# A change to a kernel

A Trainium2 kernel in raw Bass. Each change is traced through the code before it is run; then its result is given, and at the end why.

## The inputs

The reference program's inputs, by name, type and shape:

~~~text
x: float32 [4, 512, 512]
ctx_2048: float32 [4, 512, 512]
mask_BxS2_bk0: bool [4, 512]
L0_attn_in_proj_w: float32 [2320, 512]
L0_attn_out_proj_w: float32 [512, 1024]
L0_attn_D: float32 [16]
L0_attn_dt_bias: float32 [16]
L0_attn_A_log: float32 [16]
L0_attn_bnorm_w: float32 [128]
L0_attn_cnorm_w: float32 [128]
L0_attn_ln_w: float32 [512]
L0_attn_ln_b: float32 [512]
L0_ffn_W_r: float32 [512, 1]
L0_ffn_b_r: float32 [1]
L0_ffn_W1: float32 [512, 2048]
L0_ffn_b1: float32 [2048]
L0_ffn_W2: float32 [2048, 512]
L0_ffn_b2: float32 [512]
L0_ffn_position_ids: int32 [4, 1024]
L0_ffn_cache_position: int32 [1024]
L1_attn_weight_qkv: float32 [768, 512]
L1_attn_weight_proj: float32 [512, 512]
L1_ffn_w1: float32 [1408, 512]
L1_ffn_w2: float32 [512, 1408]
L1_ffn_w3: float32 [1408, 512]
~~~

## The kernel

This version passes the check below. Parts that the changes do not touch are left out, as marked.

~~~python
from contextlib import ExitStack
import numpy as np
import concourse.bass as bass
from concourse import mybir
F32 = mybir.dt.float32
F32R = mybir.dt.float32r
BF16 = mybir.dt.bfloat16
U32 = mybir.dt.uint32
U8 = mybir.dt.uint8
ALU = mybir.AluOpType
ACT = mybir.ActivationFunctionType
AX = mybir.AxisListType
# ... lines 13 to 15 left out
P = 128
BATCH, SEQ, D = 4, 512, 512
NT = BATCH * SEQ // P
TPB = SEQ // P
KD = D // P
EPS = 1e-5
DI, DS, NH, HD = 1024, 128, 16, 64
DPROJ = 2 * DI + 2 * DS + NH
HG = 4
NG = NH // HG
SLOTS = 128
# ... lines 27 to 29 left out
AH, AKV, AHD = 16, 4, 32
# ... lines 31 to 41 left out
        self.engine, self.sig, self.seen = engine, sig, {}
    def wait_ge(self, name, count):
        if self.seen.get(name, 0) < count:
            self.engine.wait_ge(self.sig(name), count)
            self.seen[name] = count
# ... lines 47 to 52 left out
class Banks:
    def __init__(self, banks):
        self.banks, self.turn, self.n, self.of, self.let_go = banks, list(range(len(banks))), 0, {}, {}
    def claim(self, w, key, name, count):
        at = self.turn[self.n % len(self.turn)]
        self.n += 1
        if at in self.let_go:
            w.wait_ge(*self.let_go[at])
        self.let_go[at] = (name, count)
        self.of[key] = self.banks[at]
        return self.banks[at]
    def use(self, turn):
        self.turn, self.n = turn, 0
class Region:
    def __init__(self, nc, start, end):
        self.nc, self.at, self.end = nc, start, end
    def room(self, shape, dt):
        size = SIZE[dt]
        for extent in shape[1:]:
            size *= extent
        return -(-size // 32) * 32
    def one(self, name, shape, dt=F32):
        at, self.at = self.at, self.at + self.room(shape, dt)
        assert self.at <= self.end, (name, self.at, self.end)
        return self.nc.alloc_sbuf_tensor_at(name, list(shape), dt, offset=at)
    def ring(self, name, count, shape, dt=F32):
        return [self.one(f"{name}_{n}", shape, dt) for n in range(count)]
def decoder_kernel(nc, x_in, ctx_in, ctxT_in, mask_in, win_in, wout_in, d_in, dtb_in, alog_in, bw_in, cw_in,
                   lnw_in, lnb_in, wr_in, br_in, w1_in, b1_in, w2_in, b2_in, wqkv_in, wproj_in,
                   f1_in, f2_in, f3_in, out):
    with ExitStack() as top:
        signals = {}
        def sig(name):
            if name not in signals:
                signals[name] = top.enter_context(nc.semaphore(name))
            return signals[name]
        banks = Banks([top.enter_context(nc.psum_tensor(f"bank{i}", [P, 512], F32)) for i in range(8)])
        top_end = nc.sbuf_usable_end // 32 * 32
# ... lines 91 to 93 left out
        mhalf = fixed.one("mhalf", [P, 8])
        ph = Region(nc, fixed.at, top_end)
        win_hi, win_lo = (ph.one(n, [P, KD, DPROJ], F32R) for n in ("win_hi", "win_lo"))
        win_end = ph.at
        wout_hi, wout_lo = (ph.one(n, [P, DI // P, D], F32R) for n in ("wout_hi", "wout_lo"))
        lnw, lnb = ph.one("lnw", [P, KD]), ph.one("lnb", [P, KD])
        bw, cw, bcw = (ph.one(n, [P, 1]) for n in ("bw", "cw", "bcw"))
        dvec, dtb, nega = (ph.one(n, [P, NH]) for n in ("dvec", "dtb", "nega"))
# ... lines 102 to 104 left out
        a_mv = ph.ring("a_mv", 2, [P, TPB, 2])
        a_rs = ph.ring("a_rs", 2, [P, 6, TPB])
        un = ph.one("un", [P, D])
# ... lines 108 to 110 left out
        dt = ph.ring("dt", 2, [P, 4, NH])
        dth = ph.ring("dth", 2, [P, NH], F32R)
# ... lines 113 to 134 stand in the diff
            return ap.rearrange("p (h d) -> p h d", d=HD)
        def order_of(m):
            b, c = divmod(m, TPB)
            return 3 * b + c - 1, 3 * b + c
        rt = Region(nc, fixed.at, top_end)
        gathered_hi, gathered_lo = (rt.one(n, [P, KD, BATCH * SLOTS], F32R) for n in ("gathered_hi", "gathered_lo"))
        place_start = rt.at
        place = rt.ring("place", BATCH, [P, SEQ])
# ... lines 143 to 157 left out
        ph = Region(nc, rt.at, qtmp_start)
# ... lines 159 to 162 left out
        before = ph.one("before", [P, P])
        count = ph.one("count", [P, SLOTS])
# ... lines 165 to 173 left out
        wrow, spare = ph.one("wrow", [P, SEQ]), ph.one("spare", [P, SEQ])
# ... lines 175 to 178 left out
        ph = Region(nc, fin.at, qtmp_start)
# ... lines 180 to 206 left out
        at = spread("at", 1, [P, 3, BATCH * AH])[0]
# ... lines 208 to 248 left out
        def tensor_program(e):
# ... lines 250 to 260 left out
            def turn_un(i):
                bank = banks.claim(w, ("un", i), "uT_hi", i + 1)
                w.wait_ge("consts", 2)
                w.wait_ge("u_ready", i + 1)
                turn(bank, un, KD, ident).then_inc(sig("u_turned"), 1)
            def project(i, n):
                a, b = cuts[n]
                let_go = [("bc_scaled", i + 1), ("xs_ready", 2 * i + 1), ("xs_ready", 2 * i + 2),
                          ("z_ready", 2 * i + 1), ("z_ready", 2 * i + 2)][n]
                bank = banks.claim(w, ("proj", i, n), *let_go)
                w.wait_ge("win_lo", n + 1)
                w.wait_ge("uT_lo", i + 1)
                hi, lo = a_uT_hi[i % 2], a_uT_lo[i % 2]
                product(bank[:, 0:b - a], [pair for k in range(KD) for pair in thrice(
                    hi[:, k, :], lo[:, k, :], win_hi[:, k, a:b], win_lo[:, k, a:b])]).then_inc(sig("projected"), 1)
            def turn_bc(m):
                bank = banks.claim(w, ("bcT", m), "bcT_ready", m + 1)
                w.wait_ge("bc_scaled", m + 1)
                turn(bank, bc[m % 2], 2, ident).then_inc(sig("bc_turned"), 1)
# ... lines 280 to 286 stand in the diff
                e.matmul(bank[:, 2 * NH:3 * NH], ones[:], da, start=True, stop=True).then_inc(sig("sums_done"), 1)
            def pair(m):
                bank = banks.claim(w, ("pair", m), "cb_ready", m + 1)
                w.wait_ge("bcT_ready", m + 1)
                e.matmul(bank[:, 0:P], cb[:], cT[:], start=True, stop=True).then_inc(sig("pair_done"), 1)
# ... lines 292 to 298 stand in the diff
                    n = (2 * G + k) % 4
                    made = product(bank[:, k * 2 * P:(k + 1) * 2 * P],
                                   [(beyond_r[:], half[n][:].rearrange("p a b -> p (a b)")) for half in (da_hi, da_lo)])
# ... lines 302 to 311 left out
            def y_product(m, n):
                bank = banks.claim(w, ("y", m, n), "y_added", 2 * m + n + 1)
                w.wait_ge("xs_ready", 2 * m + 2)
                for j in range(NH // 2):
                    h = n * NH // 2 + j
                    w.wait_ge("w_ready", NG * m + h // HG + 1)
# ... lines 318 to 320 left out
            def state_product(m):
                if m % TPB == TPB - 1:
                    return
                _, si = order_of(m)
                for n in range(2):
                    bank = banks.claim(w, ("state", m, n), "state_ready", 2 * si + n + 1)
                    w.wait_ge("xs_weighted", si + 1)
                    e.matmul(bank[:], bc[m % 2][:, 0:DS], xs[m % 2][:, n * 512:(n + 1) * 512],
                             start=True, stop=True).then_inc(sig("state_done"), 1)
# ... lines 330 to 333 left out
            def mix_out(k):
                bank = banks.claim(w, ("out", k), "x_mixed", k + 1)
                w.wait_ge("win_lo", NP)
                w.wait_ge("yT_lo", 2 * k + 2)
                product(bank[:], [pair for c in range(DI // P) for pair in thrice(
# ... lines 339 to 347 stand in the diff
                    turn_bc(m)
                    sums(m)
                    decay(m, 0)
                if i + 1 < NT:
                    turn_un(i + 1)
# ... lines 353 to 358 stand in the diff
                if new:
                    project(i, 1)
                    project(i, 2)
                if mix:
# ... lines 363 to 370 left out
                if mix:
                    decay(m, 3)
                if new:
                    project(i, 4)
                if mix:
                    off_product(m, 1)
# ... lines 377 to 384 stand in the diff
                turn(bank, b_u[i % 2], KD, ident).then_inc(sig("u_turned"), 1)
            def scores(i):
                b = i // TPB
                bank = banks.claim(w, ("scores", i), "masked", i + 1)
# ... lines 389 to 397 left out
            def recall(i):
                b = i // TPB
                bank = banks.claim(w, ("read", i), "x_recalled", i + 1)
                w.wait_ge("pT_ready", i + 1)
                w.wait_ge(f"ctx_loaded_{b % 2}", 16 * (b // 2 + 1))
                t = pT[i % 2]
# ... lines 404 to 410 stand in the diff
                                       ident[:])
                made.then_inc(sig("route_turn"), 1)
            def positions(b):
                bank = banks.claim(w, ("pos", b), "route_step", 10 * b + 6)
# ... lines 415 to 419 left out
            def gather(b):
                bank = banks.claim(w, ("rows", b), "gathered_lo", b + 1)
                w.wait_ge("picked", b + 1)
                for k in range(KD):
                    made = product(bank[:, k * P:(k + 1) * P],
# ... lines 425 to 431 stand in the diff
                    turn_p(i - 2)
# ... lines 433 to 444 left out
            accs = [banks.claim(w, ("acc", b), "blk_ready", b + 1) for b in range(BATCH)]
# ... lines 446 to 452 stand in the diff
                for k in range(KD):
                    cols = slice(k * P, (k + 1) * P)
                    pairs += thrice(hi[:, cols], lo[:, cols], gathered_hi[:, k, :], gathered_lo[:, k, :])
# ... lines 456 to 513 left out
            def turn_bf16(key, src, n, ready, let_go, turned):
                for part, a in enumerate(range(0, n, 8)):
# ... lines 516 to 518 left out
                    half = bank[:].bitcast(BF16)
# ... lines 520 to 541 left out
            for n in range(NT + 5):
# ... lines 543 to 565 left out
                if n < NT:
# ... lines 567 to 584 stand in the diff
                                ALU.subtract, ALU.mult).then_inc(sig("u_ready"), 1)
            def low_uT(i):
                w.wait_ge("uT_hi", i + 1)
                e.tensor_tensor(a_uT_lo[i % 2][:].rearrange("p k n -> p (k n)"), un[:],
                                a_uT_hi[i % 2][:].bitcast(F32).rearrange("p k n -> p (k n)"),
                                ALU.subtract).then_inc(sig("uT_lo"), 1)
            def low_piece(n):
                w.wait_ge("win_hi", n + 1)
                hi, lo, _, _ = todo[n]
                e.tensor_tensor(lo, piece_view(n), hi.bitcast(F32), ALU.subtract).then_inc(sig("win_lo"), 1)
            def dt_raw(i):
# ... lines 596 to 603 stand in the diff
            def scale_bc(i):
                bank = banks.of["proj", i, 0]
                w.wait_ge("bc_rms", 2 * i + 2)
                for n in range(2):
# ... lines 608 to 625 stand in the diff
                if m % TPB:
# ... lines 627 to 630 left out
                w.wait_ge("mixer_consts", 2)
                e.tensor_scalar(cT[:], bank[:, P:2 * P], bcw[:], None, ALU.mult).then_inc(sig("bcT_ready"), 1)
            def mask_pair(m):
                w.wait_ge("consts", 6)
                w.wait_ge("pair_done", m + 1)
# ... lines 636 to 642 stand in the diff
                    h = q * HG + k * HG // 2
                    made = e.tensor_tensor(
                        da_hi[(2 * G + k) % 4][:], upto[:].unsqueeze(1).broadcast_to([P, HG // 2, P]),
                        dth[m % 2][:, h:h + HG // 2].bitcast(F32).unsqueeze(2).broadcast_to([P, HG // 2, P]),
                        ALU.mult)
                made.then_inc(sig("da_hi"), 1)
# ... lines 649 to 654 left out
            def scale_off(m, n):
# ... lines 656 to 658 left out
                half = NH // 2
# ... lines 660 to 678 left out
            def gate_z(i, n):
                part = zs[i % 2][:, n * 512:(n + 1) * 512]
                w.wait_ge("z_tanh", 2 * i + n + 1)
                e.scalar_tensor_tensor(out=part, in0=part, scalar=1.0, in1=banks.of["proj", i, 3 + n][:],
                                       op0=ALU.add, op1=ALU.mult).then_inc(sig("z_ready"), 1)
# ... lines 684 to 692 left out
            def add_state(m):
                b, c = divmod(m, TPB)
                if c == TPB - 1:
                    return
                _, si = order_of(m)
                for n in range(2):
                    bank, part = banks.of["state", m, n], state[:, n * 512:(n + 1) * 512]
                    w.wait_ge("state_done", 2 * si + n + 1)
                    if c:
                        w.wait_ge("state_decayed", 2 * b + c)
                        e.tensor_tensor(part, part, bank[:], ALU.add).then_inc(sig("state_ready"), 1)
                    else:
                        if b:
                            w.wait_ge("off_done", 6 * b)
                        e.tensor_copy(part, bank[:]).then_inc(sig("state_ready"), 1)
            def low_yT(k, n):
                cols = slice(n * 512, (n + 1) * 512)
                w.wait_ge("yT_hi", 2 * k + n + 1)
                e.tensor_tensor(yT_lo[:, cols], banks.of["yT", k, n][:], yT_hi[:, cols].bitcast(F32),
                                ALU.subtract).then_inc(sig("yT_lo"), 1)
            def add_mixed(k):
                w.wait_ge("x_scaled", k + 1)
                w.wait_ge("out_done", k + 1)
                e.scalar_tensor_tensor(out=x[k][:], in0=banks.of["out", k][:], scalar=0.5, in1=x[k][:],
# ... lines 717 to 749 stand in the diff
                    spread_hi(m, 2)
                    weigh_pair(m, 1)
                    spread_hi(m, 3)
                if old:
                    low_yT(k, 0)
                if mix:
# ... lines 756 to 788 stand in the diff
                    w.wait_ge(done, n)
                e.tensor_scalar(tmp.bitcast(U32), val.bitcast(U32), 0x7F800000, None, ALU.bitwise_and).then_inc(
                    sig("vector_step"), 1)
                w.wait_ge("vector_step", own.next())
                e.tensor_scalar(tmp, tmp, 2.0 ** -6, 1.5 * 2.0 ** 20, ALU.max, ALU.mult).then_inc(
                    sig("vector_step"), 1)
                w.wait_ge("vector_step", own.next())
                e.tensor_tensor(val, val, tmp, ALU.add).then_inc(sig("vector_step"), 1)
                w.wait_ge("vector_step", own.next())
                e.tensor_tensor(val, val, tmp, ALU.subtract).then_inc(sig(done), 1)
# ... lines 799 to 830 left out
                e.scalar_tensor_tensor(out=x[i][:], in0=banks.of["read", i][:], scalar=sm[i % 3][:, 5:6], in1=x[i][:],
                                       op0=ALU.mult, op1=ALU.add).then_inc(sig("x_recalled"), 1)
# ... lines 833 to 835 left out
            def weigh(i):
# ... lines 837 to 843 left out
                w.wait_ge("small_loaded", 176)
                w.wait_ge("vector_step", own.next())
                e.tensor_tensor_reduce(spare[:], u, wr[:], 1.0, 0.0, ALU.mult, ALU.add,
                                       r[:, 2, c:c + 1]).then_inc(sig("vector_step"), 1)
                dotted.append(own.next())
            def weights_done(b):
                wc = route[b][:, 2, :]
                w.wait_ge("vector_step", dotted[TPB * b + TPB - 1])
# ... lines 852 to 858 stand in the diff
                    made = e.tensor_scalar(spare[:], wrow[:], wc[:, c:c + 1], None, ALU.is_ge, ALU.add,
# ... lines 860 to 867 left out
                for c in range(1, TPB):
                    w.wait_ge("route_step", 10 * b + 1 + c)
                    e.tensor_tensor(acc[:, c:c + 1], acc[:, c - 1:c], sel[:, c - 1:c], ALU.add).then_inc(
                        sig("route_step"), 1)
            def pick_slots(b):
                r = route[b]
                mean, rstd, sel, acc, pos = (r[:, n, :] for n in (0, 1, 4, 5, 6))
# ... lines 875 to 878 left out
                e.tensor_scalar(pos, pos, -1.0, None, ALU.add).then_inc(sig("route_step"), 1)
# ... lines 880 to 886 left out
                e.tensor_scalar(acc, sel, -1.0, 1.0, ALU.mult, ALU.add).then_inc(sig("route_step"), 1)
# ... lines 888 to 890 left out
                e.scalar_tensor_tensor(out=mean, in0=mean, scalar=-1.0, in1=rstd, op0=ALU.mult,
                                       op1=ALU.mult).then_inc(sig("route_step"), 1)
                w.wait_ge("route_step", 10 * b + 10)
# ... lines 894 to 900 stand in the diff
                flat = wq[:, b].rearrange("p k n -> p (k n)")
# ... lines 902 to 970 left out
            def ternary_done(n):
                w.wait_ge("vector_step", own.next())
                dst = (f1, f3, f2)[n][:].rearrange("p a b -> p (a b)")
# ... lines 974 to 1018 left out
            def attend_softmax(n):
                s = n % BATCH
                raw, low, expd = (at[:, k, 0:(s + 1) * AH] for k in range(3))
# ... lines 1022 to 1035 left out
            def attend_weights(n):
                s = n % BATCH
                raw, low, expd = (at[:, k, 0:(s + 1) * AH] for k in range(3))
# ... lines 1039 to 1179 left out
                    for k in range(4 * n + 4, 4 * n + 8):
                        add_routed(k)
# ... lines 1182 to 1192 stand in the diff
            def high_uT(i):
                bank = banks.of["un", i]
                w.wait_ge("small_loaded", 112)
                w.wait_ge("u_turned", i + 1)
                if i >= 2:
                    w.wait_ge("projected", 5 * (i - 1))
                for k in range(KD):
                    for dst in (a_uT_hi[i % 2][:, k, :], un[:, k * P:(k + 1) * P]):
                        made = e.activation(dst, bank[:, k * P:(k + 1) * P], ACT.Identity, bias=lnb[:, k:k + 1],
                                            scale=lnw[:, k:k + 1])
                made.then_inc(sig("uT_hi"), 1)
            def square_bc(i):
                bank = banks.of["proj", i, 0]
                w.wait_ge("projected", 5 * i + 1)
                if i >= 2:
                    w.wait_ge("bc_scaled", i - 1)
                    w.wait_ge("bc_turned", i - 1)
                    w.wait_ge("state_done", 2 * state_count(i - 2))
                for n in range(2):
                    made = e.activation(bc[i % 2][:, n * DS:(n + 1) * DS], bank[:, n * DS:(n + 1) * DS], ACT.Square,
                                        accum_out=sq[i % 2][:, n:n + 1])
# ... lines 1214 to 1220 stand in the diff
                w.wait_ge("dt_log", 3 * i + 2)
                e.activation(lg, lg, ACT.Ln, bias=1.0).then_inc(sig("dt_log"), 1)
            def keep_xs(i, n):
                w.wait_ge("projected", 5 * i + 2 + n)
                if i >= 2:
                    w.wait_ge("y_done", 2 * (i - 2) + 2)
                    w.wait_ge("y_skip", i - 1)
                    w.wait_ge("state_done", 2 * state_count(i - 2))
                e.activation(xs[i % 2][:, n * 512:(n + 1) * 512], banks.of["proj", i, 1 + n][:], ACT.Copy).then_inc(
                    sig("xs_ready"), 1)
            def tanh_z(i, n):
                w.wait_ge("projected", 5 * i + 4 + n)
                if i >= 2:
                    w.wait_ge("y_gated", 2 * (i - 2) + 2)
                e.activation(zs[i % 2][:, n * 512:(n + 1) * 512], banks.of["proj", i, 3 + n][:], ACT.Tanh,
                             scale=0.5).then_inc(sig("z_tanh"), 1)
            def exp_sums(m):
                w.wait_ge("sums_done", m + 1)
                if m >= 2:
                    w.wait_ge("state_decayed", decay_count(m - 2))
                    w.wait_ge("off_scaled", 2 * off_count(m - 2))
                    w.wait_ge("xs_weighted", state_count(m - 2))
                e.activation(ex[m % 2][:].rearrange("p a h -> p (a h)"), banks.of["sums", m][:, 0:3 * NH],
                             ACT.Exp).then_inc(sig("ex_ready"), 1)
            def exp_decay(m, q):
                G = NG * m + q
# ... lines 1247 to 1295 stand in the diff
                    exp_decay(m, 2)
                if new:
                    tanh_z(i, 0)
                if mix:
                    exp_decay(m, 3)
# ... lines 1301 to 1304 left out
            def keep_uT(i):
# ... lines 1306 to 1308 left out
                e.activation(b_uT[i % 2][:], banks.of["u", i][:], ACT.Copy).then_inc(sig("uT_hi"), 1)
# ... lines 1310 to 1314 left out
            def keep_pT(i):
# ... lines 1316 to 1318 left out
                e.activation(pT[i % 2][:], banks.of["p", i][:], ACT.Copy).then_inc(sig("pT_ready"), 1)
            def keep_row(b):
# ... lines 1321 to 1335 stand in the diff
                    keep_pT(i - 2)
# ... lines 1337 to 1352 left out
            def high_half(m, f):
# ... lines 1354 to 1356 left out
                e.activation(half_hi[m][f % 2][:], wchunk[m][f % WCHUNKS][:], ACT.Copy).then_inc(
                    sig(f"half_hi_{m}"), 1)
            def gelu(f):
                w.wait_ge("small_loaded", 176)
# ... lines 1361 to 1367 left out
                e.activation(hT_hi[f % 2][:], c_h[f % 2][:], ACT.Copy).then_inc(sig("hT_hi"), 1)
            def keep_x(i):
                b, c = divmod(i, TPB)
                w.wait_ge("kept_ready", b + 1)
# ... lines 1372 to 1378 stand in the diff
            high_half(1, 0)
# ... lines 1380 to 1391 left out
            e.activation(wqkv_hi[:], wqkv[:], ACT.Copy).then_inc(sig("wqkv_hi"), 1)
# ... lines 1393 to 1405 left out
            def exp_keys(n):
                low, expd = (at[:, k, 0:(n % BATCH + 1) * AH] for k in (1, 2))
# ... lines 1408 to 1455 left out
        def gpsimd_program(e):
            w = Waits(e, sig)
            def diagonal(ap, start, op, pattern, slope, fill, name, n):
                e.memset(ap, start).then_inc(sig(name), 1)
# ... lines 1460 to 1470 stand in the diff
                e.tensor_scalar(r1, var, EPS, 1.0, ALU.add, ALU.mult).then_inc(sig("stat_step"), 1)
                w.wait_ge("stat_step", n + 1)
                e.tensor_tensor(r1, r1, half, ALU.pow).then_inc(sig("stat_step"), 1)
                w.wait_ge("stat_step", n + 2)
                e.tensor_tensor(tmp, r1, r1, ALU.mult).then_inc(sig("stat_step"), 1)
                w.wait_ge("stat_step", n + 3)
                e.tensor_tensor(tmp, tmp, var, ALU.mult).then_inc(sig("stat_step"), 1)
                w.wait_ge("stat_step", n + 4)
                e.tensor_scalar(r2, tmp, EPS, 1.0, ALU.add, ALU.mult).then_inc(sig("stat_step"), 1)
                w.wait_ge("stat_step", n + 5)
                e.tensor_tensor(r2, r2, half, ALU.pow).then_inc(sig("stat_step"), 1)
                w.wait_ge("stat_step", n + 6)
                e.tensor_tensor(rr, r1, r2, ALU.mult).then_inc(sig("stat_step"), 1)
                e.tensor_scalar(gain, r1, 1.0, 1.0, ALU.add, ALU.mult).then_inc(sig("stat_step"), 1)
                e.tensor_tensor(shift, mean, r1, ALU.mult).then_inc(sig("stat_step"), 1)
                w.wait_ge("stat_step", n + 9)
                e.tensor_scalar(shift, shift, -1.0, 1.0, ALU.mult, ALU.mult).then_inc(sig("stat_step"), 1)
            def root_bc(i):
                s = sq[i % 2]
                w.wait_ge("bc_squared", i + 1)
# ... lines 1491 to 1499 stand in the diff
                    h = q * HG + k * HG // 2
                    made = e.tensor_tensor(
                        da_lo[(2 * G + k) % 4][:], upto[:].unsqueeze(1).broadcast_to([P, HG // 2, P]),
                        dt[m % 2][:, 3, h:h + HG // 2].unsqueeze(2).broadcast_to([P, HG // 2, P]), ALU.mult)
                made.then_inc(sig("da_lo"), 1)
            def skip_y(m):
                w.wait_ge("xs_ready", 2 * m + 2)
# ... lines 1507 to 1513 stand in the diff
                if m % TPB == 0:
# ... lines 1515 to 1519 left out
                e.tensor_tensor(y[m % 2][:, cols], y[m % 2][:, cols], off[:], ALU.add).then_inc(sig("y_off"), 1)
# ... lines 1521 to 1530 left out
            e.memset(mhalf[:], -0.5).then_inc(sig("consts"), 1)
            diagonal(upto[:], 1.0, ALU.is_ge, 1, -1, 0.0, "consts", 4)
# ... lines 1533 to 1541 stand in the diff
                if new:
# ... lines 1543 to 1556 stand in the diff
                e.tensor_scalar(mv[:, 2:3], mv[:, 1:2], EPS, 1.0, ALU.add, ALU.mult).then_inc(sig(name), 1)
                w.wait_ge(name, 2 * n + 1)
                e.tensor_tensor(mv[:, 2:3], mv[:, 2:3], mhalf[:, 0:1], ALU.pow).then_inc(sig(name), 1)
            def hide_masked(b):
# ... lines 1561 to 1563 left out
                e.tensor_scalar(hide[b % 2][:], mk[b % 2][:], -1.0, 1e30, ALU.add, ALU.mult).then_inc(
# ... lines 1565 to 1684 left out
                    attend_last(a)
# ... lines 1686 to 1697 stand in the diff
                else:
# ... lines 1699 to 1703 left out
                e.dma_start(mk[b % 2][:], mask_in[b:b + 1, :].broadcast_to([P, SEQ])).then_inc(
# ... lines 1705 to 1708 left out
            def load_chunk(f):
                for m, src in enumerate((w1_in, w2_in)):
                    if f >= WCHUNKS:
                        w.wait_ge(f"half_lo_{m}", f - WCHUNKS + 1)
                    e.dma_start(wchunk[m][f % WCHUNKS][:], src[:, f, :]).then_inc(
                        sig(f"wchunk{m}_{f % WCHUNKS}"), 16)
            def load_stage(n):
# ... lines 1716 to 1734 stand in the diff
            e.dma_start(wr[:], wr_in.broadcast_to([P, D])).then_inc(sig("small_loaded"), 16)
            e.dma_start(br[:], br_in.broadcast_to([P, 1])).then_inc(sig("small_loaded"), 16)
            load_memory(1)
            e.dma_start(b1[:], b1_in).then_inc(sig("small_loaded"), 16)
            e.dma_start(b2[:], b2_in.broadcast_to([P, D])).then_inc(sig("small_loaded"), 16)
# ... lines 1740 to 1765 left out
def kernel(**inputs):
# ... lines 1767 to 1803 left out
    for n, a in laid.items():
        a = np.ascontiguousarray(a)
        arrays[n + "_in"] = a
        args.append(nc.dram_tensor(n + "_in", a.shape, mybir.dt.from_np(a.dtype), kind="ExternalInput").ap())
# ... lines 1808 to 1811 left out
~~~

## The check

Each version is built for the chip and then run in the instruction-level simulator with its race detector on. The run must end, and the outputs must be finite and agree with the reference within bounds. A version can fail by a data race, a semaphore race, a deadlock, NaN or inf, wrong values, a read of memory that it has not written, or a refusal by the build. The simulator fills memory that was never written with NaN and refuses most reads of bytes that still belong to an earlier tile. The race detector takes semaphore waits and drains, with what follows from them, as order. Queue order serves between TensorE's matmuls and transposes, except in the row-tile case below; on another engine it does not order a compute instruction's write after an earlier compute instruction's read, whatever the distance. It also counts as data races, when nothing orders them, two engines on one PSUM bank and 32-partition quadrant, reads included; two matmuls from different row tiles of one tiling mode into one bank and quadrant; and two Pool instructions in which different Q7 cores both read or both write the same 16 partitions, the cores being counted from each operand's start partition. A wait on an engine's compute instruction covers its earlier compute instructions. Most reads of SBUF or PSUM bytes last written under another tensor's name are refused, padding included.

## Change 1, to the kernel above

~~~diff
--- before.py
+++ after.py
@@ -113,22 +113,29 @@
         cb, cT = ph.one("cb", [P, P]), ph.one("cT", [P, P])
         xs, zs = ph.ring("xs", 2, [P, DI]), ph.ring("zs", 2, [P, DI])
         ex = ph.ring("ex", 2, [P, 3, NH])
+        land_at = [ph.at]
         da_hi, da_lo = (ph.ring(n, 4, [P, HG // 2, P], F32R) for n in ("da_hi", "da_lo"))
-        pieces_at = [ph.at]
+        land_at.append(ph.at)
         wgt = ph.ring("wgt", NG, [P, HG, P])
-        pieces_at.append(ph.at)
+        land_at.append(ph.at)
         y = ph.ring("y", 2, [P, DI])
+        land_at.append(ph.at)
+        yT_hi, yT_lo = ph.one("yT_hi", [P, DI], F32R), ph.one("yT_lo", [P, DI], F32R)
         off = ph.one("off", [P, 512])
-        yT_hi, yT_lo = ph.one("yT_hi", [P, DI], F32R), ph.one("yT_lo", [P, DI], F32R)
         state = ph.one("state", [P, DI])
-        piece = [Region(nc, at, top_end).one(f"piece_{n}", [P, KD * 512]) for n, at in enumerate(pieces_at)]
+        land = [Region(nc, at, top_end).one(f"land_{n}", [P, KD * 512]) for n, at in enumerate(land_at)]
         cuts = [(2 * DI, DPROJ), (DI, DI + 512), (DI + 512, 2 * DI), (0, 512), (512, DI)]
         todo = [(win_hi[:, :, a:b], win_lo[:, :, a:b], win_in[:, :, a:b], b - a) for a, b in cuts]
         todo += [(wout_hi[:, a:a + KD, :], wout_lo[:, a:a + KD, :], wout_in[:, a:a + KD, :], D)
                  for a in range(0, DI // P, KD)]
         NP = len(todo)
+        lands = [0, 1, 2, 3, 0, 2, 3]
+        rounds = [lands[:n].count(lands[n]) for n in range(NP)]
+        groups = [(0, 0, 1), (0, 1, TPB)] + [(b, 0, TPB) for b in range(1, BATCH)]
+        def group_of(i):
+            return min(i, 1) if i < TPB else i // TPB + 1
         def piece_view(n):
-            return piece[n % 2][:, 0:KD * todo[n][3]].rearrange("p (k n) -> p k n", k=KD)
+            return land[lands[n]][:, 0:KD * todo[n][3]].rearrange("p (k n) -> p k n", k=KD)
         def heads(ap, a, b):
             return ap[:, a:b].unsqueeze(2).broadcast_to([P, b - a, HD])
         def by_head(ap):
@@ -280,7 +287,7 @@
             def sums(m):
                 bank = banks.claim(w, ("sums", m), "ex_ready", m + 1)
                 w.wait_ge("consts", 8)
-                w.wait_ge("dt_step", 5 * m + 5)
+                w.wait_ge("dt_step", 6 * m + 6)
                 da = dt[m % 2][:, 2, :]
                 e.matmul(bank[:, 0:NH], upto[:], da, start=True, stop=True)
                 e.matmul(bank[:, NH:2 * NH], beyond[:], da, start=True, stop=True)
@@ -292,7 +299,7 @@
             def decay(m, q):
                 G = NG * m + q
                 bank = banks.claim(w, ("decay", G), "decay_exp", G + 1)
-                w.wait_ge("mixer_consts", 3)
+                w.wait_ge("mixer_consts", 1)
                 w.wait_ge("da_hi", G + 1)
                 w.wait_ge("da_lo", G + 1)
                 for k in range(2):
@@ -339,9 +346,15 @@
                     yT_hi[:, c * P:(c + 1) * P], yT_lo[:, c * P:(c + 1) * P], wout_hi[:, c, :],
                     wout_lo[:, c, :])]).then_inc(sig("out_done"), 1)
             turn_un(0)
-            for i in range(NT + 2):
+            project(0, 0)
+            project(0, 1)
+            project(0, 2)
+            turn_un(1)
+            project(0, 3)
+            project(0, 4)
+            for i in range(1, NT + 2):
                 m, k = i - 1, i - 2
-                new, mix, old = i < NT, 0 <= m < NT, 0 <= k
+                new, mix, old = i < NT, m < NT, 0 <= k
                 if new:
                     project(i, 0)
                 if mix:
@@ -353,6 +366,7 @@
                 if mix:
                     pair(m)
                 if old:
+                    state_product(m - 1)
                     turn_y(k, 0)
                 if mix:
                     decay(m, 1)
@@ -377,8 +391,6 @@
                     y_product(m, 1)
                 if old:
                     mix_out(k)
-                if mix:
-                    state_product(m)
             def turn_u(i):
                 bank = banks.claim(w, ("u", i), "uT_hi", NT + i + 1)
                 w.wait_ge("u_ready", NT + i + 1)
@@ -404,7 +416,7 @@
                 product(bank[:], [(t[:, k * P:(k + 1) * P], ctx[b % 2][:, k, :]) for k in range(TPB)]).then_inc(
                     sig("recalled"), 1)
             def spread_weights(b):
-                bank = banks.claim(w, ("row", b), "row_ready", b + 1)
+                bank = banks.claim(w, ("row", b), "route_kept", 3 * b + 1)
                 w.wait_ge("weighed", b + 1)
                 for c in range(TPB):
                     made = e.transpose(bank[:, c * P:(c + 1) * P], route[b][:, 2, c:c + 1].broadcast_to([P, P]),
@@ -425,7 +437,7 @@
                                    [(u3[b % 2][:, c, k * P:(k + 1) * P], pick[:, c, :]) for c in range(TPB)])
                 made.then_inc(sig("route_turn"), 1)
             def turn_pick(b):
-                bank = banks.claim(w, ("place", b), "placed", b + 1)
+                bank = banks.claim(w, ("place", b), "route_kept", 3 * b + 3)
                 turn(bank, pick[:].rearrange("p c s -> p (c s)"), TPB, ident).then_inc(sig("route_turn"), 1)
             for i in range(NT + 2):
                 if 2 <= i:
@@ -446,7 +458,7 @@
             banks.use([(banks.n + k) % 8 for k in range(8 - BATCH)])
             def ffn_up(f):
                 bank = banks.claim(w, ("up", f), "gelu", f + 1)
-                w.wait_ge("placed", BATCH)
+                w.wait_ge("route_kept", 3 * BATCH)
                 w.wait_ge("half_lo_0", f + 1)
                 hi, lo = half_hi[0][f % 2], half_lo[0][f % 2]
                 pairs = []
@@ -567,18 +579,22 @@
                     qkv_product(n)
         def vector_program(e):
             w, own = Waits(e, sig), Steps()
-            def a_stats(b):
-                w.wait_ge(f"x_loaded_{b}", 64)
-                for c in range(TPB):
+            def a_stats(g):
+                b, first, end = groups[g]
+                if g:
+                    w.wait_ge(f"x_loaded_{b}", 64 - 16 * first)
+                else:
+                    w.wait_ge("x_first", 16)
+                for c in range(first, end):
                     made = e.bn_stats(a_st[:, c, :], x[b * TPB + c][:])
                 made.then_inc(sig("vector_step"), 1)
                 w.wait_ge("vector_step", own.next())
-                for c in range(TPB):
+                for c in range(first, end):
                     made = e.bn_aggr(a_mv[b % 2][:, c, :], a_st[:, c, :])
                 made.then_inc(sig("a_moments"), 1)
             def normal(i):
                 b, c = divmod(i, TPB)
-                w.wait_ge("stat_step", 10 * b + 10)
+                w.wait_ge("stat_step", 10 * group_of(i) + 10)
                 if i:
                     w.wait_ge("uT_lo", i)
                 e.tensor_scalar(un[:], x[i][:], a_mv[b % 2][:, c, 0:1], a_rs[b % 2][:, 2, c:c + 1],
@@ -596,8 +612,11 @@
                 bank = banks.of["proj", i, 0]
                 w.wait_ge("small_loaded", 112)
                 w.wait_ge("bc_squared", i + 1)
+                if i:
+                    w.wait_ge("dt_step", 6 * i)
                 if i >= 2:
                     w.wait_ge("sums_done", i - 1)
+                    w.wait_ge("da_hi", NG * (i - 1))
                     w.wait_ge("da_lo", NG * (i - 1))
                 e.tensor_tensor(dt[i % 2][:, 0, :], bank[:, 2 * DS:2 * DS + NH], dtb[:], ALU.add).then_inc(
                     sig("dt_step"), 1)
@@ -608,18 +627,6 @@
                     made = e.tensor_scalar(bc[i % 2][:, n * DS:(n + 1) * DS], bank[:, n * DS:(n + 1) * DS],
                                            sq[i % 2][:, 2 + n:3 + n], None, ALU.mult)
                 made.then_inc(sig("bc_scaled"), 1)
-            def dt_rest(i):
-                raw, lg, da, low = (dt[i % 2][:, n, :] for n in range(4))
-                w.wait_ge("dt_log", 3 * i + 3)
-                e.scalar_tensor_tensor(out=da, in0=raw, scalar=0.0, in1=lg, op0=ALU.max, op1=ALU.add).then_inc(
-                    sig("dt_step"), 1)
-                w.wait_ge("mixer_consts", 1)
-                w.wait_ge("dt_step", 5 * i + 2)
-                e.tensor_tensor(da, da, nega[:], ALU.mult).then_inc(sig("dt_step"), 1)
-                w.wait_ge("dt_step", 5 * i + 3)
-                e.tensor_copy(dth[i % 2][:], da).then_inc(sig("dt_step"), 1)
-                w.wait_ge("dt_step", 5 * i + 4)
-                e.tensor_tensor(low, da, dth[i % 2][:].bitcast(F32), ALU.subtract).then_inc(sig("dt_step"), 1)
             def turned_bc(m):
                 bank = banks.of["bcT", m]
                 w.wait_ge("bc_turned", m + 1)
@@ -636,7 +643,7 @@
                 e.tensor_tensor(cb[:], banks.of["pair", m][:, 0:P], upto[:], ALU.mult).then_inc(sig("cb_ready"), 1)
             def spread_hi(m, q):
                 G = NG * m + q
-                w.wait_ge("dt_step", 5 * m + 5)
+                w.wait_ge("dt_step", 6 * m + 6)
                 if G >= 2:
                     w.wait_ge("decay_summed", G - 1)
                 for k in range(2):
@@ -717,33 +724,42 @@
                                        op0=ALU.mult, op1=ALU.add).then_inc(sig("x_mixed"), 1)
             a_stats(0)
             normal(0)
-            w.wait_ge("nega_exp", 1)
-            e.tensor_scalar(nega[:], nega[:], -1.0, None, ALU.mult).then_inc(sig("mixer_consts"), 1)
-            e.tensor_tensor(bcw[:], bw[:], cw[:], ALU.mult).then_inc(sig("mixer_consts"), 1)
+            low_piece(0)
+            low_uT(0)
+            low_piece(1)
+            a_stats(1)
+            low_piece(2)
             w.wait_ge("consts", 8)
             e.tensor_copy(beyond_r[:], beyond[:]).then_inc(sig("mixer_consts"), 1)
-            low_piece(0)
-            low_uT(0)
-            for i in range(NT + 2):
+            w.wait_ge("small_loaded", 112)
+            e.tensor_tensor(bcw[:], bw[:], cw[:], ALU.mult).then_inc(sig("mixer_consts"), 1)
+            normal(1)
+            dt_raw(0)
+            scale_bc(0)
+            low_piece(3)
+            low_piece(4)
+            low_uT(1)
+            gate_z(0, 0)
+            gate_z(0, 1)
+            low_piece(5)
+            for i in range(1, NT + 2):
                 m, k = i - 1, i - 2
-                new, mix, old = i < NT, 0 <= m < NT, 0 <= k
+                new, mix, old = i < NT, m < NT, 0 <= k
                 if i + 1 < NT:
                     normal(i + 1)
-                if i == 0:
-                    low_piece(1)
                 if mix:
                     spread_hi(m, 0)
                     turned_bc(m)
+                if old:
+                    add_state(m - 1)
                 if new:
                     dt_raw(i)
                 if mix:
                     spread_hi(m, 1)
                 if new:
                     scale_bc(i)
-                    dt_rest(i)
-                if i == 0:
-                    low_piece(2)
-                    low_piece(3)
+                if i == 1:
+                    low_piece(6)
                 if mix:
                     mask_pair(m)
                     weigh_pair(m, 0)
@@ -756,33 +772,25 @@
                     scale_off(m, 0)
                 if i + 1 < NT:
                     low_uT(i + 1)
-                if i == 0:
-                    low_piece(4)
                 if mix:
                     weigh_pair(m, 2)
                     gate_y(m, 0)
                 if new:
                     gate_z(i, 0)
-                if i == 0:
-                    low_piece(5)
                 if mix:
                     weigh_pair(m, 3)
                 if old:
                     low_yT(k, 1)
                 if new:
                     gate_z(i, 1)
-                if i == 0:
-                    low_piece(6)
                 if mix:
                     scale_off(m, 1)
                     gate_y(m, 1)
                     decay_state(m)
-                if i + 2 < NT and (i + 2) % TPB == 0:
-                    a_stats((i + 2) // TPB)
+                if i + 3 < NT and (i + 3) % TPB == 0:
+                    a_stats((i + 3) // TPB + 1)
                 if old:
                     add_mixed(k)
-                if mix:
-                    add_state(m)
             dotted = []
             def to_fp8(val, tmp, done, n):
                 if n:
@@ -852,7 +860,7 @@
                 e.tensor_scalar(wc, wc, br[:], None, ALU.add).then_inc(sig("weighed"), 1)
             def select(b):
                 wc, cnt, sel, acc = (route[b][:, n, :] for n in range(2, 6))
-                w.wait_ge("row_ready", b + 1)
+                w.wait_ge("route_kept", 3 * b + 1)
                 w.wait_ge("weighed", b + 1)
                 w.wait_ge("vector_step", dotted[-1])
                 for c in range(TPB):
@@ -894,7 +902,7 @@
                 e.tensor_scalar(rstd, rstd, 1.0, None, ALU.add).then_inc(sig("kept_ready"), 1)
             def low_gathered(b):
                 slots = slice(b * SLOTS, (b + 1) * SLOTS)
-                w.wait_ge("gathered_hi", b + 1)
+                w.wait_ge("route_kept", 3 * b + 2)
                 e.tensor_tensor(gathered_lo[:, :, slots], banks.of["rows", b][:].rearrange("p (k s) -> p k s", k=KD),
                                 gathered_hi[:, :, slots].bitcast(F32), ALU.subtract).then_inc(sig("gathered_lo"), 1)
             def memory_limits(b):
@@ -1182,11 +1190,11 @@
         def scalar_program(e):
             w = Waits(e, sig)
             def high_piece(n):
-                w.wait_ge(f"piece_{n % 2}", 16 * (n // 2 + 1))
+                w.wait_ge(f"land_{lands[n]}", 16 * (rounds[n] + 1))
                 e.activation(todo[n][0], piece_view(n), ACT.Copy).then_inc(sig("win_hi"), 1)
             def scale_x(i):
                 b, c = divmod(i, TPB)
-                w.wait_ge("stat_step", 10 * b + 10)
+                w.wait_ge("stat_step", 10 * group_of(i) + 10)
                 w.wait_ge("u_ready", i + 1)
                 e.activation(x[i][:], x[i][:], ACT.Identity, bias=a_rs[b % 2][:, 4, c:c + 1],
                              scale=a_rs[b % 2][:, 3, c:c + 1]).then_inc(sig("x_scaled"), 1)
@@ -1214,7 +1222,7 @@
                 made.then_inc(sig("bc_squared"), 1)
             def log_dt(i):
                 raw, lg = dt[i % 2][:, 0, :], dt[i % 2][:, 1, :]
-                w.wait_ge("dt_step", 5 * i + 1)
+                w.wait_ge("dt_step", 6 * i + 1)
                 e.activation(lg, raw, ACT.Abs).then_inc(sig("dt_log"), 1)
                 w.wait_ge("dt_log", 3 * i + 1)
                 e.activation(lg, lg, ACT.Exp, scale=-1.0).then_inc(sig("dt_log"), 1)
@@ -1247,49 +1255,57 @@
                 if m:
                     w.wait_ge("y_done", 2 * (m - 1) + q // 2 + 1)
                 else:
-                    w.wait_ge("win_lo", NP)
+                    w.wait_ge("win_lo", 2)
                 w.wait_ge("decay_summed", G + 1)
                 e.activation(wgt[q][:].rearrange("p a b -> p (a b)"), banks.of["decay", G][:], ACT.Exp).then_inc(
                     sig("decay_exp"), 1)
             def high_yT(k, n):
                 w.wait_ge("y_turned", 2 * k + n + 1)
-                w.wait_ge("out_done", k)
+                if k:
+                    w.wait_ge("out_done", k)
+                else:
+                    w.wait_ge("win_lo", NP)
                 e.activation(yT_hi[:, n * 512:(n + 1) * 512], banks.of["yT", k, n][:], ACT.Copy).then_inc(
                     sig("yT_hi"), 1)
-            w.wait_ge("small_loaded", 112)
-            e.activation(nega[:], nega[:], ACT.Exp).then_inc(sig("nega_exp"), 1)
             high_piece(0)
-            scale_x(0)
             high_uT(0)
             high_piece(1)
-            for i in range(NT + 2):
+            high_piece(2)
+            square_bc(0)
+            e.activation(nega[:], nega[:], ACT.Exp).then_inc(sig("nega_exp"), 1)
+            log_dt(0)
+            high_piece(3)
+            keep_xs(0, 0)
+            high_piece(4)
+            high_uT(1)
+            scale_x(0)
+            scale_x(1)
+            keep_xs(0, 1)
+            tanh_z(0, 0)
+            tanh_z(0, 1)
+            high_piece(5)
+            for i in range(1, NT + 2):
                 m, k = i - 1, i - 2
-                new, mix, old = i < NT, 0 <= m < NT, 0 <= k
+                new, mix, old = i < NT, m < NT, 0 <= k
+                if mix:
+                    exp_sums(m)
                 if i + 1 < NT:
                     scale_x(i + 1)
+                if mix:
+                    exp_decay(m, 0)
                 if new:
                     square_bc(i)
-                if mix:
-                    exp_sums(m)
-                if i == 0:
-                    high_piece(2)
-                    high_piece(3)
+                if i == 1:
+                    high_piece(6)
                 if new:
                     log_dt(i)
-                if mix:
-                    exp_decay(m, 0)
                 if i + 1 < NT:
                     high_uT(i + 1)
-                if i == 0:
-                    high_piece(4)
                 if mix:
                     exp_decay(m, 1)
                 if new:
                     keep_xs(i, 0)
                     keep_xs(i, 1)
-                if i == 0:
-                    high_piece(5)
-                    high_piece(6)
                 if old:
                     high_yT(k, 0)
                 if mix:
@@ -1321,15 +1337,15 @@
                 w.wait_ge("route_turn", 4 * b + 1)
                 if b:
                     w.wait_ge("route_step", 10 * (b - 1) + 1)
-                e.activation(wrow[:], banks.of["row", b][:], ACT.Copy).then_inc(sig("row_ready"), 1)
+                e.activation(wrow[:], banks.of["row", b][:], ACT.Copy).then_inc(sig("route_kept"), 1)
             def high_gathered(b):
                 w.wait_ge("route_turn", 4 * b + 3)
                 e.activation(gathered_hi[:, :, b * SLOTS:(b + 1) * SLOTS],
                              banks.of["rows", b][:].rearrange("p (k s) -> p k s", k=KD), ACT.Copy).then_inc(
-                    sig("gathered_hi"), 1)
+                    sig("route_kept"), 1)
             def keep_place(b):
                 w.wait_ge("route_turn", 4 * b + 4)
-                e.activation(place[b][:], banks.of["place", b][:], ACT.Copy).then_inc(sig("placed"), 1)
+                e.activation(place[b][:], banks.of["place", b][:], ACT.Copy).then_inc(sig("route_kept"), 1)
             w.wait_ge("x_mixed", NT)
             for i in range(NT + 2):
                 if 2 <= i:
@@ -1372,7 +1388,7 @@
                 e.activation(x[i][:], x[i][:], ACT.Identity, bias=route[b][:, 0, c:c + 1],
                              scale=route[b][:, 1, c:c + 1]).then_inc(sig("x_kept"), 1)
             w.wait_ge("gathered_lo", BATCH)
-            w.wait_ge("placed", BATCH)
+            w.wait_ge("route_kept", 3 * BATCH)
             high_half(0, 0)
             high_half(0, 1)
             gelu(0)
@@ -1460,11 +1476,12 @@
                 w.wait_ge(name, n + 1)
                 e.affine_select(out=ap, in_=ap, compare_op=op, fill=fill, base=0, pattern=[[pattern, P]],
                                 channel_multiplier=slope).then_inc(sig(name), 1)
-            def stats(b):
-                r1, r2, rr, gain, shift, tmp = (a_rs[b % 2][:, n, :] for n in range(6))
-                mean, var = a_mv[b % 2][:, :, 0], a_mv[b % 2][:, :, 1]
-                half, n = mhalf[:, 0:TPB], 10 * b
-                w.wait_ge("a_moments", b + 1)
+            def stats(g):
+                b, first, end = groups[g]
+                r1, r2, rr, gain, shift, tmp = (a_rs[b % 2][:, n, first:end] for n in range(6))
+                mean, var = a_mv[b % 2][:, first:end, 0], a_mv[b % 2][:, first:end, 1]
+                half, n = mhalf[:, 0:end - first], 10 * g
+                w.wait_ge("a_moments", g + 1)
                 if b >= 2:
                     w.wait_ge("u_ready", TPB * (b - 1))
                     w.wait_ge("x_scaled", TPB * (b - 1))
@@ -1491,9 +1508,25 @@
                 e.tensor_scalar(s[:, 0:2], s[:, 0:2], 1.0 / DS, EPS, ALU.mult, ALU.add).then_inc(sig("bc_rms"), 1)
                 w.wait_ge("bc_rms", 2 * i + 1)
                 e.tensor_tensor(s[:, 2:4], s[:, 0:2], mhalf[:, 0:2], ALU.pow).then_inc(sig("bc_rms"), 1)
+            def decay_logs(i):
+                raw, lg, da, low = (dt[i % 2][:, n, :] for n in range(4))
+                w.wait_ge("dt_log", 3 * i + 3)
+                if i >= 2:
+                    w.wait_ge("sums_done", i - 1)
+                    w.wait_ge("da_hi", NG * (i - 1))
+                e.tensor_scalar(da, raw, 0.0, -1.0, ALU.max, ALU.mult).then_inc(sig("dt_step"), 1)
+                w.wait_ge("dt_step", 6 * i + 2)
+                e.tensor_tensor(da, da, lg, ALU.subtract).then_inc(sig("dt_step"), 1)
+                w.wait_ge("nega_exp", 1)
+                w.wait_ge("dt_step", 6 * i + 3)
+                e.tensor_tensor(da, da, nega[:], ALU.mult).then_inc(sig("dt_step"), 1)
+                w.wait_ge("dt_step", 6 * i + 4)
+                e.tensor_copy(dth[i % 2][:], da).then_inc(sig("dt_step"), 1)
+                w.wait_ge("dt_step", 6 * i + 5)
+                e.tensor_tensor(low, da, dth[i % 2][:].bitcast(F32), ALU.subtract).then_inc(sig("dt_step"), 1)
             def spread_lo(m, q):
                 G = NG * m + q
-                w.wait_ge("dt_step", 5 * m + 5)
+                w.wait_ge("dt_step", 6 * m + 6)
                 if G >= 2:
                     w.wait_ge("decay_summed", G - 1)
                 for k in range(2):
@@ -1507,7 +1540,7 @@
                 if m >= 2:
                     w.wait_ge("y_turned", 2 * (m - 2) + 2)
                 else:
-                    w.wait_ge("win_lo", NP)
+                    w.wait_ge("win_lo", 6)
                 e.tensor_tensor(by_head(y[m % 2][:]), by_head(xs[m % 2][:]), heads(dvec, 0, NH), ALU.mult).then_inc(
                     sig("y_skip"), 1)
             def add_off(m, n):
@@ -1533,9 +1566,12 @@
             diagonal(beyond[:], 1.0, ALU.is_gt, -1, 1, 0.0, "consts", 6)
             w.wait_ge("consts", 8)
             stats(0)
-            for i in range(NT + 2):
+            stats(1)
+            root_bc(0)
+            decay_logs(0)
+            for i in range(1, NT + 2):
                 m = i - 1
-                new, mix = i < NT, 0 <= m < NT
+                new, mix = i < NT, m < NT
                 if mix:
                     spread_lo(m, 0)
                     spread_lo(m, 1)
@@ -1543,14 +1579,15 @@
                     root_bc(i)
                 if mix:
                     spread_lo(m, 2)
+                    spread_lo(m, 3)
                     skip_y(m)
-                    spread_lo(m, 3)
+                if new:
+                    decay_logs(i)
+                if i + 2 < NT and (i + 2) % TPB == 0:
+                    stats((i + 2) // TPB + 1)
+                if mix:
                     add_off(m, 0)
-                if mix:
                     add_off(m, 1)
-                if i + 2 < NT and (i + 2) % TPB == 0:
-                    stats((i + 2) // TPB)
-                if mix:
                     weigh_xs(m)
             def rstd(mv, moments, name, n):
                 w.wait_ge(moments, n + 1)
@@ -1686,12 +1723,12 @@
         def sync_program(e):
             w = Waits(e, sig)
             def load_x(b):
-                for i in range(b * TPB, (b + 1) * TPB):
+                for i in range(max(1, b * TPB), (b + 1) * TPB):
                     e.dma_start(x[i][:], x_in[i]).then_inc(sig(f"x_loaded_{b}"), 16)
             def load_piece(n):
-                if n >= 2:
-                    w.wait_ge("win_lo", n - 1)
-                e.dma_start(piece_view(n), todo[n][2]).then_inc(sig(f"piece_{n % 2}"), 16)
+                if rounds[n]:
+                    w.wait_ge("win_lo", lands[:n].index(lands[n]) + 1)
+                e.dma_start(piece_view(n), todo[n][2]).then_inc(sig(f"land_{lands[n]}"), 16)
             def load_memory(b):
                 if b < in_win:
                     w.wait_ge("projected", len(cuts) * NT)
@@ -1716,19 +1753,24 @@
                 if n:
                     w.wait_ge("ternary", n)
                 else:
-                    w.wait_ge("placed", BATCH)
+                    w.wait_ge("route_kept", 3 * BATCH)
                 e.dma_start(stage[:], (f1_in, f3_in, f2_in)[n]).then_inc(sig("stage_loaded"), 16)
+            e.dma_start(x[0][:], x_in[0]).then_inc(sig("x_first"), 16)
+            load_piece(0)
+            for dst, src in ((lnw, lnw_in), (lnb, lnb_in)):
+                e.dma_start(dst[:], src).then_inc(sig("small_loaded"), 16)
+            load_piece(1)
+            for dst, src in ((dtb, dtb_in), (nega, alog_in), (dvec, d_in)):
+                e.dma_start(dst[:], src.broadcast_to([P, NH])).then_inc(sig("small_loaded"), 16)
+            for dst, src in ((bw, bw_in), (cw, cw_in)):
+                e.dma_start(dst[:], src).then_inc(sig("small_loaded"), 16)
             load_x(0)
-            for dst, src in ((lnw, lnw_in), (lnb, lnb_in), (bw, bw_in), (cw, cw_in)):
-                e.dma_start(dst[:], src).then_inc(sig("small_loaded"), 16)
-            for dst, src in ((dvec, d_in), (dtb, dtb_in), (nega, alog_in)):
-                e.dma_start(dst[:], src.broadcast_to([P, NH])).then_inc(sig("small_loaded"), 16)
-            load_piece(0)
-            load_piece(1)
             load_piece(2)
+            load_piece(3)
+            load_piece(4)
+            load_piece(5)
+            load_piece(6)
             load_x(1)
-            for n in range(3, NP):
-                load_piece(n)
             load_x(2)
             load_x(3)
             load_memory(0)
~~~

### Trace

1. Hunks in order, no judgement.
- Allocation: `land_at` takes four starts (before `da_hi`, before `wgt`, before `y`, after `y`). `off` moves behind `yT_lo`. `lands`, `rounds`, `groups`, `group_of` are new.
- Tensor: `dt_step` counts go from 5 to 6 per block, and `decay` waits on `mixer_consts` 1. Block 0 projections move to a prelude, and `state_product(m - 1)` runs one trip later. Routing let-go names become `route_kept`.
- Vector: `a_stats` by group, `dt_raw` gains waits, `dt_rest` is gone, new prelude, `add_state(m - 1)` moved.
- Scalar: `land_*` semaphores, `win_lo` 2 for `wgt`, `NP` for `yT_hi`, new prelude, `route_kept`.
- GpSimd: `stats(g)`, new `decay_logs`, `win_lo` 6 in `skip_y`, reordered loop.
- Sync: `x_first`, land waits, new load order.

2. Land sizes. `KD * 512` floats are 2048 * 4 = 8192 bytes. `da_hi` is 4 * (2 * 128 * 4) = 4096 bytes and `da_lo` the same, so land_0 covers exactly both. `wgt` is 4 * 2048 = 8192 (land_1), `y` is 2 * 4096 (land_2), and `yT_hi` plus `yT_lo` are 8192 (land_3). In the old version `pieces_at = [ph.at]` stood after `da_hi, da_lo`, so the old pieces lay over `wgt` and `y` only. The overlap with `da_hi` and `da_lo` is new. The sum of allocations does not grow.

3. Piece counts. `lands = [0, 1, 2, 3, 0, 2, 3]`, NP = 7, rounds = 0,0,0,0,1,1,1. Piece 4 waits `win_lo` 1, piece 5 waits 3, piece 6 waits 4. Each is the low half of the previous user of that land, and `low_piece` itself waits `win_hi`, so both readers are covered. `land_0` waits 16 and then 32, and the second DMA is issued only after the first was consumed. This closes.

4. Does the x split count? Group 0 waits `x_first` 16; group 1 waits 64 - 16 = 48, which is x[1..3]; the others wait 64. `stat_step` 10 per group: normal(0) waits 10, normal(1) 20, normal(4) waits 10 * 2 + 10 = 30. GpSimd runs stats(2) at i = 2 (4 // 4 + 1), stats(3) at i = 6, stats(4) at i = 10; vector runs a_stats(2) at i = 1, then i = 5 and i = 9. Each precedes its use. `a_stats(1)` follows normal(0), which saw `stat_step` 10, so increments of the two groups do not mix. Closes.

5. `dt_step`: dt_raw gives 6i + 1, `decay_logs` gives 6i + 2 to 6i + 6. Vector's next increment waits `dt_step` 6 * i, and the GpSimd ones follow `dt_log` 3i + 3, so two engines never increment unordered. Value: `max(raw, 0) * -1 - lg`, times `exp(A_log)`, equals the old product with the negated constant. `nega_exp` 1 is waited for. Is overwriting `low` on block i ordered after `spread_lo(i - 2)` on the same engine? `dt_raw(i)` waits `da_lo` NG * (i - 1), and GpSimd inherits it through `dt_log`. Closes. Nothing here touches PSUM from GpSimd.

6. Prelude, looking for a cycle. Tensor project(0,0) needs `win_lo` 1 and `uT_lo` 1, both early in vector. Scalar log_dt(0) needs dt_raw(0), which needs normal(1), `stat_step` 20 and `bc_squared` 1, all available. scale_bc(0) needs root_bc(0), after stats(1). high_uT(1) needs turn_un(1) after project(0,2), which needs `win_lo` 3. tanh_z(0,1) needs `projected` 5, from `win_lo` 5, from high_piece(4), earlier in scalar. No cycle; the first seven claims take fresh banks 0 to 6.

7. Who first reuses each land under its own name?
- land_1: `exp_decay` at m = 0 waits `win_lo` 2; piece 1 is the only user. Closes.
- land_2: `skip_y` waits `win_lo` 6, the low half of piece 5. Closes.
- land_3: `high_yT(0, 0)` waits `NP`, and `low_yT` follows `yT_hi`. Closes.
- land_0, `da_hi`: `spread_hi(0, 0)` on vector comes after low_piece(4) in its own queue, which does not order a write after a read. However gate_z(0,1) waits `z_tanh` 2, from `projected` 5, from project(0,4), from `win_lo` 5. Closes.

8. land_0, `da_lo`: `spread_lo(0, 0)` on GpSimd. What does it wait on? Only `w.wait_ge("dt_step", 6 * m + 6)`, i.e. 6; G = 0 and G = 1 skip `decay_summed`. It follows `decay_logs(0)`, whose waits, besides `dt_step` 2 to 5, are `dt_log` 3 and `nega_exp` 1. Scalar's log_dt(0) stands before `high_piece(3)` and `high_piece(4)`. `dt_log` depends on `dt_step` 1 from dt_raw(0), which stands in vector before `low_piece(3)` and `low_piece(4)`. Earlier GpSimd waits are `consts`, `a_moments` up to 2, `stat_step`, and `bc_squared` 1, `bc_rms`, none later than these.

9. Piece 4 is the second use of land_0: the DMA is issued after `win_lo` 1, signals `land_0` 32, then high_piece(4) and low_piece(4) read. It spans 4 * 512 * 4 = 8192 bytes, hence all of `da_lo`. Could the GpSimd have learned of its end otherwise? Issue on sync after `win_lo` 1 gives only a lower bound; completion is first known at scalar's `land_0` wait, then through `win_hi` 5 and `win_lo` 5. None of these reaches GpSimd before its i = 1 trip; `w.wait_ge("win_lo", 6)` sits in `skip_y`, after spread_lo(0,0) to (0,3). The body of `spread_lo` is printed whole, with no other wait. The Trainium skill's DMA page says that only the full completion count shows that data has landed.

10. Consequence: `spread_lo(0, 0)` and `(0, 1)` write da_lo[0..3], the second 4 KiB of land_0, with nothing ordering them against the DMA write of piece 4, scalar's read or vector's read. If GpSimd gets ahead, win_hi and win_lo for cut (0, 512) would be spoilt or the read refused by name. The unordered pair with the DMA write is met before either read, whichever side comes first.

11. Remaining places. `mixer_consts` 1 is now beyond_r and 2 is bcw; `turned_bc` waits 2. `route_kept` has three scalar increments per batch; the order of those calls is left out. `add_state(m - 1)` follows the delayed product and precedes `decay_state(m)`. Bank turns of the full loop cannot be formed, as several products are left out.

12. Weighing: the missing order on `da_lo` holds on every schedule, since no chain exists, and comes at the first mixing trip. A refused read by name or wrong values would be later effects of the same fault. The forecast is a data race between GpSimd's first `spread_lo` writes and piece 4 in land_0.

Verdict before the run: it fails with a data race (chance of passing: 4 in 100).

### Result

The version read memory that it had not written, or went out of bounds.

~~~text
RuntimeError: Attempt to read data for sbuf tensor land_0_127 (id: 84) accessed memory that's potentially conflicting with
  - da_lo_0_113 (line 77, 
~~~

## Trying a fix

Steps 8 to 10 found this fault. The refused read of `land_0_127` is piece 4's, and `da_lo_0_113` is the tensor `spread_lo(0, 0)` writes there. It shows as the refused read, not the forecast race; the message is cut after "line 77".

~~~diff
--- before.py
+++ after.py
@@ -1528,4 +1528,6 @@
                 G = NG * m + q
                 w.wait_ge("dt_step", 6 * m + 6)
+                if not G:
+                    w.wait_ge("win_lo", 5)
                 if G >= 2:
                     w.wait_ge("decay_summed", G - 1)
~~~

`win_lo` 5 is the low half of piece 4, which waits for `win_hi` 5 and so for the DMA, hence `da_lo` is written after all use of `land_0`. `low_piece(4)` needs only `root_bc(0)` and earlier work from GpSimd, all queued before this wait, so no cycle appears. No count or space changes. The remaining risk is a hidden fault in the moved `add_state`, `state_product` or the bank turns, parts of which are left out. Chance of passing: 86 in 100.

The patched version passed the check.

The pass confirms the missing order on `da_lo`; the patched version was not run on a chip. The added wait, `w.wait_ge("win_lo", 5)` for G = 0 alone, cures the fault. It gives up only the overlap of the first `da_lo` writes with piece 4's stay in `land_0`, which was the fault itself. The worry about `add_state`, `state_product` and the bank turns, in part over left-out lines, met no failure.

## Why change 1 failed

The deciding rule is the check's: most reads of bytes last written under another tensor's name are refused. Before the change the pieces lay over `wgt` and `y` only, so the first write of `da_lo` needed no wait on a piece.

A chip would be exposed too: the Trainium skill's architecture page calls unsynchronised access to the same memory a real hazard. Weights or `da_lo` could be spoilt (not run).

The trace in hindsight. Steps 8 and 9 reached the cause. Step 10 went wrong in "The unordered pair with the DMA write is met before either read", and step 12 built its forecast of a data race on it. Neither checked that a race report must come first. The DMA needs only `win_lo` 1 to be issued. `high_piece(4)` stands behind `high_piece(3)` and `keep_xs(0, 0)` on scalar, and `low_piece(4)` behind more vector work. A GpSimd write between landing and reading was therefore a plain candidate, and step 10 itself mentions a refused read before ranking it second. The printed code proves the missing order; the timing that picks the report was not computed.

Step 10 also names the wrong columns. `cuts[4]` is `(512, DI)`; `(0, 512)` is `cuts[3]`, piece 3, which lies in `land_3`. The run of the patched version showed no second fault, and the trace had claimed none.

To carry over. When a staging buffer is laid over further buffers, check that the first write of each covered buffer, on each engine, is ordered after all use of the pieces staged on its bytes, by its own wait or through a chain of waits, as `da_hi` is here. Where that order is missing, weigh a refused read by tensor name alongside a data race as the first report.
